# A change to a kernel

A Trainium2 kernel in raw Bass. Each change is traced through the code before it is run; then its result is given, and at the end why.

## The inputs

The reference program's inputs, by name, type and shape:

~~~text
x: float32 [16, 256, 128]
ctx_1024: float32 [16, 1601, 128]
g_xattn: float32 [2]
g_ffn: float32 [2]
L0_xattn_Wq: float32 [128, 128]
L0_xattn_bq: float32 [128]
L0_xattn_Wk: float32 [128, 128]
L0_xattn_bk: float32 [128]
L0_xattn_Wv: float32 [128, 128]
L0_xattn_bv: float32 [128]
L0_xattn_Wo: float32 [128, 128]
L0_xattn_bo: float32 [128]
L0_ffn_W1: float32 [8, 128, 512]
L0_ffn_b1: float32 [8, 512]
L0_ffn_W2: float32 [8, 512, 128]
L0_ffn_b2: float32 [8, 128]
L0_ffn_Wr: float32 [128, 8]
L0_ffn_br: float32 [8]
L1_xattn_Wq: float32 [128, 128]
L1_xattn_bq: float32 [128]
L1_xattn_Wk: float32 [128, 128]
L1_xattn_bk: float32 [128]
L1_xattn_Wv: float32 [128, 128]
L1_xattn_bv: float32 [128]
L1_xattn_Wo: float32 [128, 128]
L1_xattn_bo: float32 [128]
L1_ffn_W_qkv: float32 [128, 384]
L1_ffn_b_qkv: float32 [384]
L1_ffn_W_gate: float32 [128, 8]
L1_ffn_b_gate: float32 [8]
L1_ffn_W_experts: float32 [8, 128, 128]
L1_ffn_b_experts: float32 [8, 128]
~~~

## The kernel

This version passes the check below. Parts that the changes do not touch are left out, as marked.

~~~python
import numpy as np
import concourse.bass as bass
import concourse.mybir as mybir
from concourse.alu_op_type import AluOpType as ALU
from contextlib import ExitStack
F32 = mybir.dt.float32
BF16 = mybir.dt.bfloat16
U32 = mybir.dt.uint32
I32 = mybir.dt.int32
ACT = mybir.ActivationFunctionType
AX = mybir.AxisListType
B, S, D = 16, 256, 128
NK = 1601
H, HD = 16, 8
P = 128
QT = S // P
G, HG = 4, 4
E, FF = 8, 512
PT = FF // P
TOPK = 32
NC = -(-NK // P)
KC = 24
KCUT = [round(c * NK / KC) for c in range(KC + 1)]
BANK = 512
SCALE = float(1.0 / np.sqrt(HD))
EPS = 1e-5
NEG = -3.0e38
STEEP = 2.0 ** 66
GUARD = 60.0 / SCALE
ROUND = 2.0 ** -21
KPART = (0, 0, 0, 1, 1, 2)
QPART = (0, 1, 2, 0, 1, 0)
NT = len(KPART)
ROWS = NT * HD
ROWX = ROWS + 3
NG = B * G
KB = 4
QBUF = (2, 3)
def chunk(n, c):
    return min(P, n - c * P)
def flat(x):
    return x[:, :, :].rearrange("p t d -> p (t d)")
SIGNAL = dict(
    w_k=("wide_full", 1), w_v=("wide_full", 1), w_q=("wide_full", 1), u_q=("wide_full", 1), z_qk=("wide_full", 1),
    v_w1=("wide_full", 1), z_moe=("wide_full", 1), c1=("wide_full", 1), s_z=("wide_full", 1), s_0=("wide_full", 1),
    s_1=("wide_full", 1), cut_add=("cut_added", 1), n0=("score_full", 1), z_score=("score_full", 1),
    ln_turn=("small_full", 1), row_turn=("small_full", 1), u_turn=("small_full", 1), o_turn=("small_full", 1),
    o_proj=("small_full", 1), route=("small_full", 1), v_w2=("small_full", 1), z_v=("small_full", 1),
    flag=("small_full", 1), b_o=("small_full", 1), pv=("pv_done", 1), pv_z=("pv_done", 1),
    w_k_out=("wide_done", 1), w_v_out=("wide_done", 1), w_q_out=("wide_done", 1), u_q_out=("wide_done", 1),
    z_qk_out=("wide_done", 1), v_gelu=("wide_done", 1), z_moe_out=("wide_done", 1), c1_out=("wide_done", 1),
    exp_z=("wide_done", 1), exp_0=("wide_done", 1), exp_1=("wide_done", 1), cut=("cut_done", 1),
    ln_copy=("turned", 1), row_minus=("turned", 1), o_copy=("turned", 1), z_v_out=("turned", 1),
    route_exp=("route_exp_done", 1), gates=("gates_done", 1), att_copy=("att_out", 1),
    ln_stats=("normed", 1), ln_aggr=("normed", 2), ln_scale=("normed", 1), n0_max=("score_max", 1),
    z_max=("score_max", 1), n0_all=("n0_ready", 1), check=("checked", 2), least=("least_done", 5),
    o_norm=("o_done", 2), x_add=("x_done", 1), route_best=("routed", 4), route_pick=("routed", 6),
    v_add=("v_added", 1), z_add=("z_added", 8), b_o_add=("b_o_done", 1), zero_u=("u_zero", 1),
    ln_pow=("pow_done", 1), mark=("marked", 2), split=("split_done", 4), shift=("shift_done", 4),
)
ORDER = dict(
    pe="""
        cut_add c1 pv.1 n0 c1 pv.1 c1 row_turn.0 c1 s_1 n0 s_1 n0 cut_add n0 cut_add w_k.1 pv.1 s_1*2 pv.1 n0*2
        cut_add n0 cut_add s_1 pv.1 flag s_1 pv.1 cut_add n0 cut_add n0 c1 pv.1 c1 pv.1 c1 n0 c1 n0 s_1 s_0 n0 cut_add
        n0 pv.1 s_0 w_v.1 u_turn.1 s_0 pv.0 s_0 n0 pv.0 s_0 flag n0 s_0 pv.0 n0 s_0 pv.0 o_turn.1 c1 pv.0 c1 n0 pv.0
        c1 n0 pv.0 row_turn.1 c1 s_0 o_proj.1 w_v.1 s_0 n0 pv.0 s_0 n0 s_0 pv.0 n0 s_0 pv.0 s_0 ln_turn.z pv.0 n0
        s_1*2 pv.0 flag n0 pv.0 cut_add z_v cut_add c1 n0 u_turn.0 n0 pv.1 c1 pv.1 c1 n0 o_turn.0 c1 w_v.1 route.z
        z_qk n0 z_qk n0 s_1*2 o_proj.0 cut_add n0 cut_add w_v.1 s_1 pv.1 s_1 pv.1 cut_add n0 cut_add n0 flag z_moe c1
        pv.1*2 n0 c1 n0 ln_turn.v c1*2 route.v s_1*2 n0 cut_add n0 cut_add n0 z_moe row_turn.0 s_1 pv.1*2 s_1 z_score
        n0 cut_add flag cut_add c1 pv.1 z_score c1 pv.1 w_k.0 v_w1*2 n0 z_score s_1 v_w2 s_1 cut_add n0 z_score v_w2
        cut_add c1 n0 pv.1 n0 flag c1 pv.1 s_1 n0 row_turn.2 c1 n0 cut_add row_turn.1 n0*2 v_w1*2 pv.1 n0*2 c1 v_w2
        w_v.0 s_0 v_w2 s_0*2 pv.0 flag n0*2 c1 pv.0 u_turn.1 s_0*2 pv.0 n0*2 ln_turn.w c1 pv.0 v_w1*2 pv.0 n0*2 s_0
        v_w2 s_0 n0*2 w_k.0 pv.0 s_0 c1 v_w2 s_0 c1 pv.0*2 n0 s_0 pv.0 s_0 n0 z_score v_w1*2 pv.0*2 flag n0 z_score
        s_0 v_w2 w_q n0 s_0 pv.0 s_z v_w2 s_z c1 pv.0 z_score n0 s_1*2 pv_z*2 cut_add u_turn.0 cut_add z_score n0 c1
        pv.1 w_v.0 s_1 pv.1 s_1 u_turn.2 cut_add n0*2 cut_add row_turn.2 n0 c1 pv.1 n0 c1 pv.1 s_1 ln_turn.u s_1 n0*2
        cut_add row_turn.0 n0 cut_add z_score c1 pv.1 w_k.0 c1 pv.1 n0 s_1 z_score s_1 flag cut_add n0 cut_add z_score
        u_q pv.1 c1 s_1 pv.1 n0 z_score s_1 cut_add n0*2 row_turn.2 cut_add c1 pv.1 n0 w_v.0 s_1 pv.1 s_1 n0*2
        cut_add*2 n0 c1 pv.1 n0 c1 pv.1 s_1 n0 flag s_z cut_add n0 row_turn.1 c1 pv.1 s_z n0 c1 pv_z w_k.0 s_0 pv_z
        s_0 u_turn.1 s_0 n0*2 c1 pv.0*2 s_0 u_turn.2 s_0 pv.0 c1 pv.0 n0 s_0 pv.0 s_0 n0*2 s_0 flag pv.0 w_v.0 s_0
        pv.0 c1 pv.0 n0 c1 pv.0 s_0 n0 s_0 n0 s_0 pv.0 z_score s_0 pv.0 s_z pv.0 s_z pv.0 c1 n0 z_score s_1*2 pv_z*2
        cut_add u_turn.0 cut_add n0 z_score c1 pv.1 flag n0 s_1 pv.1 s_1 u_turn.2 cut_add z_score n0 cut_add c1 pv.1
        n0 c1 pv.1 s_1 row_turn.2 n0 s_1 n0 cut_add n0 cut_add c1 pv.1 c1 pv.1 s_1 n0*2 s_1 row_turn.0 cut_add n0*2
        cut_add s_1 pv.1 n0 s_1 pv.1 cut_add flag n0*2 cut_add w_k.1 pv.1 c1 pv.1 c1 n0 s_1 n0 s_1 cut_add n0 cut_add
        n0 c1 pv.1 c1 pv.1 s_1 n0 s_z n0 cut_add n0 s_z flag pv.1 s_0 n0 s_0 pv_z*2 c1 u_turn.1 c1 n0 s_0 c1 pv.0
        row_turn.1 pv.0 w_k.1 s_0 u_turn.2 s_0 pv.0 c1 pv.0 n0 s_0 pv.0 s_0 n0*2 s_0 pv.0 s_0 pv.0 n0 s_0 pv.0 s_0
        pv.0 flag s_0 pv.0 s_0 pv.0 c1 n0 pv.0 c1 n0 pv.0 c1 s_1 n0 u_turn.0 s_1 n0 cut_add n0 cut_add n0 c1 pv.1
        w_k.1 s_1 pv.1 s_1 n0*2 cut_add n0 cut_add s_1 pv.1 n0 s_1 flag pv.1 cut_add n0""",
    act="""
        exp_1*2 c1_out*4 row_minus.0 cut*2 exp_1*2 w_k_out.1 cut*2 exp_1*2 cut*2 exp_1*2 c1_out*4 cut exp_1 exp_0
        att_copy.1 exp_0 w_v_out.1 exp_0*5 c1_out*2 o_copy.1 c1_out row_minus.1 c1_out exp_0 w_v_out.1 exp_0*5
        ln_copy.z cut*2 att_copy.0 exp_1 z_v_out exp_1 c1_out*3 o_copy.0 c1_out w_v_out.1 z_qk_out*2 route_exp.z cut*2
        exp_1*2 w_v_out.1 cut*2 exp_1*2 z_moe_out c1_out*2 ln_copy.v c1_out*2 cut*2 exp_1*2 route_exp.v z_moe_out cut
        row_minus.0 cut exp_1*2 c1_out*2 w_k_out.0 v_gelu*2 cut*2 exp_1*2 c1_out*2 cut row_minus.2 exp_1 c1_out
        row_minus.1 v_gelu*2 c1_out att_copy.1 w_v_out.0 exp_0*3 c1_out exp_0*2 ln_copy.w c1_out v_gelu*2 exp_0*2
        w_k_out.0 exp_0 c1_out exp_0 c1_out exp_0*2 v_gelu*2 exp_0 w_q_out exp_0 exp_z*2 c1_out att_copy.0 cut*2 exp_1
# ... lines 96 to 128 left out
    sp="""
# ... lines 130 to 141 left out
LAG = dict(
# ... lines 143 to 163 left out
    sp={
        "k_scan.1": 59, "k_att.0": 36, "rows_out.0": 9, "rows_in.0": 9, "k_scan.0": 30, "split_out.w_k.1": 9,
        "q_in.1": 14, "k_att.1": 64, "rows_out.1": 16, "rows_in.1": 16, "q_in.0": 7, "split_out.z_qk": 10,
        "ctx_in.0": 1, "kq_in": 20, "split_out.w_k.0": 4, "rows_out.2": 20, "rows_in.2": 20, "split_out.w_q": 1,
        "split_out.u_q": 3, "ctx_in.1": 2, "x_out": 5, "x_in": 0},
)
class Timetable:
    def __init__(self):
        self.steps = {e: [] for e in ORDER}
        self.value, self.rings = {}, {}
    def settle(self):
        for engine, steps in self.steps.items():
            total = {}
            for name, key in steps:
                if name in SIGNAL:
                    sem, n = SIGNAL[name]
                    total[sem] = total.get(sem, 0) + n
                    assert (name, key) not in self.value, (name, key)
                    self.value[name, key] = total[sem]
    def number(self, engine, ring, names):
        taken = [(name, key) for name, key in self.steps[engine] if name in names]
        self.rings[ring] = {x: n for n, x in enumerate(taken)}
        return taken
    def after(self, name, *key):
        return self.value[name, key]
    def before(self, name, *key):
        return self.value[name, key] - SIGNAL[name][1]
    def turn(self, ring, name, *key):
        return self.rings[ring][name, key]
def streams():
    groups, batches = range(NG), range(B)
    S_ = {}
    def of(word, name, keys):
        S_[word] = [(name, key) for key in keys]
    for l in range(2):
        for name in ("w_k", "w_k_out", "w_v", "w_v_out"):
            of(f"{name}.{l}", name, [(l, b, k) for b in batches for k in range(4)])
        of(f"ctx_in.{l}", "ctx_in", [(l, b) for b in batches])
        for name in ("split", "split_out"):
            of(f"{name}.w_k.{l}", name, [("w_k", l, b, k) for b in batches for k in range(4)])
        for name in ("o_turn", "o_copy", "o_proj"):
            of(f"{name}.{l}", name, [(l, b) for b in batches])
        of(f"pv.{l}", "pv", [(l, g, c) for g in groups for c in range(NC)])
        of(f"q_in.{l}", "q_in", [(l, g) for g in groups])
        of(f"k_scan.{l}", "k_scan", [(l, g, hh) for g in groups for hh in range(HG)])
        of(f"k_att.{l}", "k_att", [(l, g, kb) for g in groups for kb in range(-(-NC // KB))])
        for name in (f"s_{l}", f"exp_{l}"):
            of(name, name, [(g, c) for g in groups for c in range(NC)])
    for name in ("cut", "cut_add"):
        of(name, name, [(g, c) for g in groups for c in range(NC)])
    for l in range(3):
        for name in ("row_turn", "row_minus", "shift", "rows_out", "rows_in", "u_turn", "o_norm", "att_copy"):
            of(f"{name}.{l}", name, [(l, g) for g in groups])
    for name in ("n0", "n0_max"):
        of(name, name, [(g, hh, n) for g in groups for hh in range(HG) for n in range(8)])
    for name in ("c1", "c1_out"):
        of(name, name, [(g, n, c) for g in groups for n in range(QT * HG) for c in range(2)])
    of("rank", "rank", [(n, part) for n in range(QT * HG * NG + 1) for part in range(4)])
    of("mark", "mark", [(n,) for n in range(QT * HG * NG)])
    for name in ("flag", "check"):
        of(name, name, [(g, hh) for g in groups for hh in range(HG)])
    for name in ("n0_all", "least", "kq_in"):
        of(name, name, [(g,) for g in groups])
    for name in ("z_score", "z_max"):
        of(name, name, [(g, h) for g in groups for h in range(HG)])
    for name in ("s_z", "exp_z", "pv_z"):
        of(name, name, [(g, c) for g in groups for c in range(QT)])
    for kind in "wvuz":
        for name in ("ln_stats", "ln_aggr", "ln_pow", "ln_scale", "ln_turn", "ln_copy"):
            of(f"{name}.{kind}", name, [(kind, b) for b in batches])
    for kind in "vz":
        for name in ("route", "route_best", "route_exp", "route_pick"):
            of(f"{name}.{kind}", name, [(kind, b) for b in batches])
    for name in ("w_q", "w_q_out", "u_q", "u_q_out", "z_v", "z_v_out", "x_in", "x_out"):
        of(name, name, [(b,) for b in batches])
    for name in ("z_qk", "z_qk_out", "z_moe", "z_moe_out", "z_add"):
        of(name, name, [(b, n) for b in batches for n in range(2)])
    for src in ("w_q", "u_q"):
        for name in ("split", "split_out"):
            of(f"{name}.{src}", name, [(src, b) for b in batches])
    for name in ("split", "split_out"):
        of(f"{name}.z_qk", name, [("z_qk", b, n) for b in batches for n in range(2)])
    for name in ("v_w1", "v_gelu", "v_w2", "v_add"):
        of(name, name, [(b, e) for b in batches for e in range(E)])
    for kind in "01vz":
        of(f"x_add.{kind}", "x_add", [(kind, b) for b in batches])
    return S_
ONCE = dict(pe={"w_q": [("b_o", (0,)), ("b_o", (1,))]}, act={"w_q_out": [("gates", ())]},
            dve={"ln_scale.w": [("b_o_add", (0,)), ("b_o_add", (1,))]}, pool={}, sp={})
def timetable():
    T, kinds = Timetable(), streams()
    T.steps["dve"].append(("zero_u", ()))
    for engine, order in ORDER.items():
        words = []
        for word in order.split():
            word, _, times = word.partition("*")
            words += [word] * int(times or 1)
        met = {word: -LAG[engine][word] for word in words}
        ends = [(kinds[word], LAG[engine][word], words.count(word)) for word in met]
        for _ in range(max(-(-(len(steps) + lag) // each) for steps, lag, each in ends)):
            for word in words:
                n, steps = met[word], kinds[word]
                met[word] += 1
                if 0 <= n < len(steps):
                    T.steps[engine].append(steps[n])
                if n == 0:
                    T.steps[engine].extend(ONCE[engine].get(word, ()))
    T.settle()
    return T
class Queue:
    def __init__(self, engine):
        self.engine, self.known = engine, {}
    def wait_ge(self, sem, value):
        if self.known.get(sem.num, 0) < value:
            self.known[sem.num] = value
            self.engine.wait_ge(sem, value)
class Memory:
    pass
def build(nc, a, out):
    T = timetable()
    after, before, turn = T.after, T.before, T.turn
    T.number("pe", "wide", ("w_k", "w_v", "w_q", "u_q", "z_qk", "v_w1", "z_moe", "c1", "s_z", "s_0", "s_1"))
    drains = T.number("act", "wide_out", ("w_k_out", "w_v_out", "w_q_out", "u_q_out", "z_qk_out", "v_gelu", "z_moe_out",
                                          "c1_out", "exp_z", "exp_0", "exp_1"))
    DRAIN = dict(w_k="w_k_out", w_v="w_v_out", w_q="w_q_out", u_q="u_q_out", z_qk="z_qk_out", v_w1="v_gelu",
                 z_moe="z_moe_out", c1="c1_out", s_z="exp_z", s_0="exp_0", s_1="exp_1")
    assert [(DRAIN[name], key) for name, key in T.rings["wide"]] == drains
    T.number("pe", "score", ("n0", "z_score"))
    T.number("dve", "score_out", ("n0_max", "z_max"))
    assert [(dict(n0="n0_max", z_score="z_max")[n], k) for n, k in T.rings["score"]] == list(T.rings["score_out"])
    weighings = T.number("pe", "pv", ("pv_z", "pv"))
    T.number("act", "prob", ("exp_z", "exp_0", "exp_1"))
    EXP = {"pv_z": lambda g, c: ("exp_z", (g, c)), "pv": lambda l, g, c: ("exp_%d" % l, (g, c))}
    assert [EXP[n](*k) for n, k in weighings] == list(T.rings["prob"])
    T.number("act", "below", ("cut",))
    hids = T.number("act", "hid", ("v_gelu", "z_moe_out"))
    copies = T.number("act", "att", ("att_copy",))
    norms = T.number("dve", "norm", ("ln_scale",))
    assert norms == [("ln_scale", k) for n, k in T.steps["dve"] if n == "ln_stats"]
    T.number("pool", "split", ("split",))
    k_atts, ctxs = (T.number("sp", n, (n,)) for n in ("k_att", "ctx_in"))
    smalls = T.number("pe", "small", ("b_o", "ln_turn", "row_turn", "u_turn", "o_turn", "o_proj", "route", "v_w2", "z_v",
                                      "flag"))
    ctx = ExitStack()
    with ctx, nc.allow_non_contiguous_dma(reason="small strided parts of weights and biases"):
        def sb(name, shape, dt=F32):
            return ctx.enter_context(nc.sbuf_tensor(name, shape, dt))
        def psum(name, n):
            return ctx.enter_context(nc.psum_tensor(name, [P, n], F32))
        def dram(name, shape, dt=F32):
            return nc.dram_tensor(name, shape, dt).ap()
# ... lines 315 to 317 left out
        m.iota8, m.half, m.gates = sb("iota8", [P, E]), sb("half", [P, QT]), sb("gates", [P, 4])
# ... lines 319 to 325 left out
        b_o = [m.b_rows[64:65, l * D:(l + 1) * D] for l in range(2)]
# ... lines 327 to 335 left out
        m.k_scan = [[sb(f"k_scan{l}_{n}", [P, NK], BF16) for n in range(2)] for l in range(2)]
        m.k_att = [sb(f"k_att{n}", [P, HG, KB * P], BF16) for n in range(3)]
        m.kq_self = [(sb(f"k_self{n}", [P, HG, S], BF16), sb(f"q_self{n}", [P, HG, S], BF16)) for n in range(2)]
# ... lines 339 to 372 left out
        def semaphore(name):
            return ctx.enter_context(nc.semaphore(name))
        m.sem = {name: semaphore(name) for name in sorted({s for s, _ in SIGNAL.values()})}
        sem = m.sem
        cand_done, ranked, redo = semaphore("cand_done"), semaphore("ranked"), semaphore("redo")
        consts, filled, m.set_up = semaphore("consts_done"), semaphore("ones_filled"), semaphore("zeros_set")
        sem["z_summed"], blanked = semaphore("z_summed"), semaphore("zero_rows_set")
        prep_in, weights_in = semaphore("prep_weights_in"), semaphore("weights_in")
        x_in = [semaphore(f"x_in{n}") for n in range(5)]
        ctx_in, x_out = semaphore("ctx_in"), semaphore("x_out")
        split_out = [semaphore(f"split_out{n}") for n in range(2)]
        q_in = [[semaphore(f"q{l}_in{n}") for n in range(QBUF[l])] for l in range(2)]
        k_scan_in = [[semaphore(f"k_scan{l}_in{n}") for n in range(2)] for l in range(2)]
        rows_out = [semaphore(f"rows{l}_out") for l in range(3)]
        k_att_in = [semaphore(f"k_att_in{n}") for n in range(3)]
        kq_in = [semaphore(f"kq_self_in{n}") for n in range(2)]
# ... lines 389 to 411 left out
        ALL_PREP, ALL_LOADS = 16 * len(prep_loads), 16 * len(loads)
# ... lines 413 to 432 left out
        def stored(name, key):
            n = turn("split", "split", name, *key)
            return split_out[n % 2], 96 * (n // 2 + 1)
        def scan_tile(g, n):
            return HG * QT * g + n
        STAGES = dict(w=0, v=0, u=1, z=1)
        many_reg = nc.vector.alloc_register("many_reg")
        with nc.Block() as block:
            @block.tensor
            def _(tensor):
                q = Queue(tensor)
                def fill(name, *key):
                    n = turn("wide", name, *key)
                    if n >= 2:
                        q.wait_ge(sem["wide_done"], n - 1)
                    return wide[n % 2]
                def claim(name, *key):
                    n = turn("small", name, *key)
                    if n:
                        drain, of = small_drain(*smalls[n - 1])
                        if drain == "route_best":
                            q.wait_ge(sem["routed"], before(drain, *of) + 1)
                        elif drain == "check":
                            q.wait_ge(sem["checked"], before(drain, *of) + 1)
                        else:
                            q.wait_ge(sem[SIGNAL[drain][0]], after(drain, *of))
                    return small
                def turned(ps, src):
                    for t in range(QT):
                        r = tensor.transpose(ps[:, t * P:(t + 1) * P], src(t), m.ident[:, :])
                    r.then_inc(sem["small_full"], 1)
                q.wait_ge(consts, 1)
                q.wait_ge(sem["u_zero"], 1)
                tensor.matmul(att[:, 0:S], m.u[:, 0:P], m.u[:, :], start=True, stop=True)
                for name, key in T.steps["pe"]:
# ... lines 468 to 489 left out
                    elif name == "ln_turn":
                        kind, b = key
                        ps = claim(name, *key)
                        q.wait_ge(sem["normed"], after("ln_scale", kind, b))
                        turned(ps, lambda t: m.xn[:, t, :])
                    elif name in ("w_q", "u_q", "z_qk"):
# ... lines 496 to 501 left out
                    elif name == "n0":
                        g, hh, n = key
                        i = turn("score", name, *key)
                        if n == 0:
                            kn = HG * g + hh
                            q.wait_ge(k_scan_in[0][kn % 2], 16 * (kn // 2 + 1))
                            q.wait_ge(q_in[0][g % QBUF[0]], 32 * (g // QBUF[0]) + 16)
                        if i >= 2:
# ... lines 510 to 515 left out
                    elif name == "c1":
# ... lines 517 to 519 left out
                        if qt == 0 and c == 0:
                            kn = HG * g + hh
                            q.wait_ge(k_scan_in[1][kn % 2], 16 * (kn // 2 + 1))
                            q.wait_ge(q_in[1][g % QBUF[1]], 32 * (g // QBUF[1]) + 16)
                        a0, wd = c * 2 * BANK, min(2 * BANK, NK - c * 2 * BANK)
# ... lines 525 to 539 left out
                    elif name in ("s_0", "s_1"):
# ... lines 541 to 544 left out
                        if c % KB == 0:
                            q.wait_ge(k_att_in[kn % 3], 16 * (kn // 3 + 1))
                        if c == 0:
                            q.wait_ge(landed, 32 * (g // QBUF[l] + 1))
# ... lines 549 to 602 left out
                    elif name == "o_turn":
                        l, b = key
                        ps = claim(name, *key)
                        q.wait_ge(sem["o_done"], after("o_norm", l, G * b + G - 1))
                        turned(ps, lambda t: m.o[l][:, t, :])
                    elif name == "o_proj":
                        l, b = key
                        ps = claim(name, *key)
                        q.wait_ge(sem["turned"], after("o_copy", l, b))
                        q.wait_ge(sem["b_o_done"], after("b_o_add", l))
                        for t in range(QT):
                            tensor.matmul(ps[:, t * D:(t + 1) * D], m.oT[:, t * P:(t + 1) * P], m.w_oT[:, l, :],
# ... lines 615 to 674 left out
                    elif name == "flag":
                        g, pair = key
                        ps = claim(name, *key)
                        q.wait_ge(sem["marked"], after("mark", scan_tile(g, 2 * pair + 1)))
                        tensor.matmul(ps[0:1, 0:QT * (KC + 1)], m.ones_col[:, :], flat(m.flag),
                                      start=True, stop=True).then_inc(sem["small_full"], 1)
            @block.scalar
            def _(scalar):
                q = Queue(scalar)
                def full(name, *key):
                    n = turn("wide", name, *key)
                    q.wait_ge(sem["wide_full"], n + 1)
                    return wide[n % 2]
                def prob(name, *key):
                    n = turn("prob", name, *key)
                    if n >= 3:
                        q.wait_ge(sem["pv_done"], n - 2)
                    return m.prob[n % 3]
                for name, key in T.steps["act"]:
                    if name == "gates":
                        q.wait_ge(weights_in, ALL_LOADS)
                        scalar.activation(m.gates[:, :], m.gates[:, :], ACT.Tanh).then_inc(sem["gates_done"], 1)
                    elif name in ("w_k_out", "w_q_out", "u_q_out", "z_qk_out"):
                        src = name[:-4]
# ... lines 699 to 726 left out
                    elif name == "row_minus":
                        l, g = key
                        q.wait_ge(sem["small_full"], after("row_turn", *key))
                        if g:
                            q.wait_ge(sem["shift_done"], after("shift", l, g - 1))
# ... lines 732 to 752 left out
                    elif name == "v_gelu":
# ... lines 754 to 756 left out
                        if n >= 2:
# ... lines 758 to 760 left out
                            else:
                                q.wait_ge(sem["z_added"], after("z_add", *of))
                        for k in range(PT):
                            i = scalar.activation(hid[:, k, :], ps[:, k * S:(k + 1) * S], ACT.Gelu_apprx_tanh,
                                                  bias=m.b_1[:, e, k:k + 1])
                        i.then_inc(sem["wide_done"], 1)
                    elif name == "z_moe_out":
# ... lines 768 to 771 left out
                        else:
                            q.wait_ge(sem["z_added"], after("z_add", *of))
                        scalar.activation(m.hid[n % 2][:, :, :].rearrange("p a b -> p (a b)"), ps[:, :],
                                          ACT.Copy).then_inc(sem["wide_done"], 1)
# ... lines 776 to 810 left out
            def _(vector):
# ... lines 812 to 827 left out
                def merge(tile, part):
# ... lines 829 to 832 left out
                    if part == 0:
                        q.wait_ge(cand_done, 4 * (tile + 1))
                        vector.max(cand[:, 0:8], lower).then_inc(ranked, 1)
                        yield
                        q.wait_ge(ranked, done + 1)
                        if tile >= 16:
                            q.wait_ge(sem["least_done"], after("least", tile // 8 - 2))
                        vector.max(best[0], upper).then_inc(ranked, 1)
                        yield
                    else:
                        q.wait_ge(ranked, done + 2 * part)
                        vector.match_replace(left, best[part - 1], upper if part == 1 else left, NEG).then_inc(ranked, 1)
                        yield
                        q.wait_ge(ranked, done + 2 * part + 1)
                        vector.max(best[part], left).then_inc(ranked, 1)
                        yield
                for name, key in T.steps["dve"]:
                    if name == "zero_u":
                        vector.memset(m.u[:, :], 0.0).then_inc(sem["u_zero"], 1)
                        for blank in (*m.q[0], *m.k_scan[0], *m.q[1], *m.k_scan[1]):
                            vector.memset(blank[:, :] if len(blank.shape) == 2 else flat(blank), 0.0)
                        for blank in (*m.k_att, *(x for pair in m.kq_self for x in pair)):
                            i = vector.memset(flat(blank), 0.0)
                        i.then_inc(blanked, 1)
                        q.wait_ge(blanked, 1)
                        for blank in (*m.k_att, *(x for x, _ in m.kq_self)):
                            i = vector.memset(blank[32:ROWX, :, :], 1.0)
                        i.then_inc(blanked, 1)
                    elif name == "b_o_add":
                        l, = key
                        q.wait_ge(sem["small_full"], after("b_o", l))
                        vector.tensor_tensor(b_o[l], small[64:65, l * D:(l + 1) * D], b_o[l],
                                             ALU.add).then_inc(sem["b_o_done"], 1)
                    elif name == "ln_stats":
                        kind, b = key
                        if kind == "w":
                            q.wait_ge(x_in[b % 5], 16 * (b // 5 + 1))
                        else:
                            q.wait_ge(sem["x_done"], after("x_add", dict(v="0", u="v", z="1")[kind], b))
                        q.wait_ge(sem["normed"], before(name, *key))
                        for t in range(QT):
                            i = vector.bn_stats(m.stats[:, t, :], m.x[b % 5][:, t, :])
                        i.then_inc(sem["normed"], 1)
                    elif name == "ln_aggr":
                        done = before(name, *key)
                        q.wait_ge(sem["normed"], done)
# ... lines 879 to 882 left out
                        vector.tensor_scalar_add(m.rstd[:, :], m.mv[:, :, 1], EPS).then_inc(sem["normed"], 1)
                    elif name == "ln_scale":
                        kind, b = key
                        q.wait_ge(sem["pow_done"], after("ln_pow", *key))
# ... lines 887 to 892 left out
                        i.then_inc(sem["normed"], 1)
                    elif name == "n0_max":
                        g, hh, n = key
                        qt, c = divmod(n, 4)
# ... lines 897 to 903 left out
                    elif name == "n0_all":
                        g, = key
                        q.wait_ge(sem["score_max"], after("n0_max", g, HG - 1, 7))
                        if g:
                            q.wait_ge(sem["small_full"], after("row_turn", 0, g - 1))
                        vector.tensor_reduce(m.mx[0][:, :], m.part[:, :, :], AX.X, ALU.max).then_inc(sem["n0_ready"], 1)
                    elif name == "z_max":
# ... lines 911 to 913 left out
                        if g and h == 0:
                            q.wait_ge(sem["small_full"], after("row_turn", 2, g - 1))
                        vector.tensor_reduce(m.mx[2][:, h * QT:(h + 1) * QT],
                                             score[i % 2][:, :].rearrange("p (q s) -> p q s", q=QT), AX.X,
# ... lines 918 to 927 left out
                    elif name == "check":
# ... lines 929 to 936 left out
                        with vector.If(vector.snap(many_reg, min_val=0, max_val=P) > 0):
                            vector.sem_clear(redo)
                            steps = 0
                            for n in range(QT):
# ... lines 941 to 943 left out
                                for i in range(1, TOPK // 8):
                                    vector.match_replace(s[:, :], best[i - 1], s[:, :], NEG).then_inc(redo, 1)
                                    steps += 1
                                    vector.wait_ge(redo, steps)
                                    vector.max(best[i], s[:, :]).then_inc(redo, 1)
                                    steps += 1
                                    vector.wait_ge(redo, steps)
                        vector.nop(nofuse=True).then_inc(sem["checked"], 1)
                    elif name == "least":
# ... lines 953 to 957 left out
                        if g:
                            q.wait_ge(sem["small_full"], after("row_turn", 1, g - 1))
                        vector.scalar_tensor_tensor(m.th[:, :], greatest, -1.0, greatest, ALU.mult,
                                                    ALU.max).then_inc(sem["least_done"], 1)
# ... lines 962 to 991 left out
                    elif name == "x_add":
# ... lines 993 to 1004 left out
                        elif kind == "v":
                            q.wait_ge(sem["v_added"], after("v_add", b, E - 1))
                            vector.scalar_tensor_tensor(flat(x), flat(m.r["v"].acc), m.gates[:, 2:3], flat(x), ALU.mult,
                                                        ALU.add).then_inc(sem["x_done"], 1)
                        else:
                            z = m.r["z"].acc
                            done = after("z_add", b, QT - 1)
                            q.wait_ge(sem["z_added"], done)
                            q.wait_ge(sem["o_done"], after("o_norm", 2, G * b + G - 1))
                            vector.tensor_tensor(flat(z), flat(z), flat(m.o[2]), ALU.add).then_inc(sem["z_summed"], 1)
                            q.wait_ge(sem["z_summed"], b + 1)
                            vector.scalar_tensor_tensor(flat(x), flat(z), m.gates[:, 3:4], flat(x), ALU.mult,
                                                        ALU.add).then_inc(sem["x_done"], 1)
                    elif name == "route_best":
# ... lines 1019 to 1021 left out
                        if b:
                            q.wait_ge(sem["routed"], after("route_pick", kind, b - 1))
                        vector.tensor_copy(flat(r.s), small[:, 0:QT * E]).then_inc(sem["routed"], 1)
                        q.wait_ge(sem["routed"], done + 1)
                        for t in range(QT):
# ... lines 1027 to 1035 left out
                    elif name == "route_pick":
# ... lines 1037 to 1040 left out
                        if b:
                            if kind == "v":
                                q.wait_ge(sem["v_added"], after("v_add", b - 1, E - 1))
                            else:
                                q.wait_ge(sem["z_added"], after("z_add", b - 1, QT - 1))
                        for k, dst in ((0, r.one), (1, r.two)):
                            for t in range(QT):
# ... lines 1048 to 1050 left out
                        q.wait_ge(sem["routed"], done + 2)
                        vector.tensor_tensor(flat(r.one), flat(r.one), flat(r.two), ALU.add).then_inc(sem["routed"], 1)
                        q.wait_ge(sem["routed"], done + 3)
                        whole = r.one if kind == "v" else r.e
# ... lines 1055 to 1061 left out
                    elif name == "v_add":
# ... lines 1063 to 1068 left out
                        elif e:
                            q.wait_ge(sem["v_added"], after("v_add", b, e - 1))
                        for t in range(QT):
                            y, w = small[:, t * D:(t + 1) * D], r.one[:, t, e:e + 1]
                            if e == 0:
                                i = vector.tensor_scalar(r.acc[:, t, :], y, w, None, ALU.mult)
                            else:
                                i = vector.scalar_tensor_tensor(r.acc[:, t, :], y, w, r.acc[:, t, :], ALU.mult, ALU.add)
                        i.then_inc(sem["v_added"], 1)
                    elif name == "z_add":
                        b, t = key
# ... lines 1080 to 1085 left out
                        for e in range(E):
# ... lines 1087 to 1089 left out
                            else:
                                q.wait_ge(sem["z_added"], done + e)
                                i = vector.scalar_tensor_tensor(r.acc[:, t, :], y[:, e * D:(e + 1) * D], w, r.acc[:, t, :],
                                                                ALU.mult, ALU.add)
                            i.then_inc(sem["z_added"], 1)
            @block.gpsimd
            def _(gpsimd):
# ... lines 1097 to 1116 left out
                for name, key in T.steps["pool"]:
# ... lines 1118 to 1151 left out
                    elif name == "shift":
                        l, g = key
                        done, minus, res, rows = before(name, *key), m.minus[l], m.res[l], m.shift[l]
                        q.wait_ge(sem["turned"], after("row_minus", *key))
                        if g:
                            q.wait_ge(rows_out[l], 16 * g)
                        gpsimd.tensor_copy(rows[:, 0, :], minus[:, :]).then_inc(sem["shift_done"], 1)
                        q.wait_ge(sem["shift_done"], done + 1)
                        gpsimd.tensor_tensor(res[:, :], minus[:, :], rows[:, 0, :],
                                             ALU.subtract).then_inc(sem["shift_done"], 1)
                        q.wait_ge(sem["shift_done"], done + 2)
                        gpsimd.tensor_copy(rows[:, 1, :], res[:, :]).then_inc(sem["shift_done"], 1)
                        q.wait_ge(sem["shift_done"], done + 3)
                        gpsimd.tensor_tensor(rows[:, 2, :], res[:, :], rows[:, 1, :],
                                             ALU.subtract).then_inc(sem["shift_done"], 1)
            @block.sync
            def _(sync):
                q = Queue(sync)
                def load_prep():
                    for dst, src in prep_loads:
                        sync.dma_start(dst, src).then_inc(prep_in, 16)
                def load_weights():
                    for dst, src in loads:
                        sync.dma_start(dst, src).then_inc(weights_in, 16)
                load_prep()
                for name, key in T.steps["sp"]:
                    if name == "x_in":
                        b, = key
                        if b >= 5:
                            q.wait_ge(x_out, 16 * (b - 4))
                        sync.dma_start(m.x[b % 5][:, :, :],
                                       a["x"][b, :, :].rearrange("(t p) d -> p t d", p=P)).then_inc(x_in[b % 5], 16)
                    elif name == "ctx_in":
                        l, b = key
                        n = turn("ctx_in", name, *key)
                        if n:
                            q.wait_ge(sem["wide_full"], after("w_v", *ctxs[n - 1][1], 3))
                            q.wait_ge(sem["wide_full"], after("w_k", *ctxs[n - 1][1], 3))
                        sync.dma_start(m.ctxT[:, :], a["ctx_1024"][b, :, :]).then_inc(ctx_in, 16)
                        if n == 0:
                            load_weights()
                    elif name == "split_out":
                        src, of = key[0], key[1:]
                        i = turn("split", "split", *key)
                        part = m.split[i % 2][1]
                        a0 = of[2] * BANK if src == "w_k" else 0
                        n = min(BANK, NK - a0) if src == "w_k" else S
                        if src == "w_k":
                            stack, parts = d.k_stack[of[0]][of[1]], KPART
                        elif src == "z_qk":
                            stack, parts = d.self_stack[of[1]][of[0]], (QPART, KPART)[of[1]]
                        else:
                            stack, parts = d.q_stack[STAGES[src[0]]][of[0]], QPART
                        q.wait_ge(sem["split_done"], after("split", *key))
                        for k in range(NT):
                            sync.dma_start(stack[k, :, :, a0:a0 + n].rearrange("j h s -> h j s"),
                                           part[:, parts[k], 0:n]).then_inc(split_out[i % 2], 16)
                    elif name == "q_in":
                        l, g = key
                        b, j = divmod(g, G)
                        q.wait_ge(blanked, 2)
                        q.wait_ge(*stored(*(("w_q", (b,)), ("u_q", (b,)))[l]))
                        if g >= QBUF[l]:
                            q.wait_ge(sem["wide_full"], after("s_%d" % l, g - QBUF[l], NC - 1))
                        sync.dma_start(m.q[l][g % QBUF[l]][0:ROWS, :, :], d.q_stack[l][b, :, :, j * HG:(j + 1) * HG, :]
                                       .rearrange("n j h s -> (n j) h s")).then_inc(q_in[l][g % QBUF[l]], 16)
                    elif name == "k_scan":
                        l, g, hh = key
                        b, kn = g // G, HG * g + hh
                        if kn % H == 0:
                            for k in range(4):
                                q.wait_ge(*stored("w_k", (l, b, k)))
                        if kn >= 2 and l == 0:
                            q.wait_ge(sem["score_full"], after("n0", (kn - 2) // HG, (kn - 2) % HG, 7))
                        elif kn >= 2:
                            q.wait_ge(sem["wide_full"], after("c1", (kn - 2) // HG, (kn - 2) % HG * QT + 1, 1))
                        sync.dma_start(m.k_scan[l][kn % 2][0:ROWS, :], d.k_stack[l][b, :, :, kn % H, :]
                                       .rearrange("n j s -> (n j) s")).then_inc(k_scan_in[l][kn % 2], 16)
                    elif name == "rows_out":
                        l, g = key
                        q.wait_ge(sem["shift_done"], after("shift", *key))
                        sync.dma_start(d.rows[l][g // G, :, g % G, :, :].rearrange("k a s -> a k s"),
                                       m.shift[l][:, :, :]).then_inc(rows_out[l], 16)
                    elif name == "rows_in":
                        l, g = key
                        if l < 2:
                            dst, landed = m.q[l][g % QBUF[l]], q_in[l][g % QBUF[l]]
                        else:
                            dst, landed = m.kq_self[g % 2][1], kq_in[g % 2]
                        q.wait_ge(rows_out[l], 16 * (g + 1))
                        sync.dma_start(dst[ROWS:ROWX, :, :].rearrange("k h s -> k (h s)"),
                                       d.rows[l][g // G, :, g % G, :, :].rearrange("k a s -> k (a s)")).then_inc(landed, 16)
                    elif name == "k_att":
                        l, g, kb = key
                        b, j = divmod(g, G)
                        n = turn("k_att", name, *key)
                        a0, wd = kb * KB * P, min(KB * P, NK - kb * KB * P)
                        q.wait_ge(blanked, 2)
                        for k in range(4):
                            q.wait_ge(*stored("w_k", (l, b, k)))
                        if n >= 3:
                            pl, pg, pb = k_atts[n - 3][1]
                            q.wait_ge(sem["wide_full"], after("s_%d" % pl, pg, min(KB * pb + KB, NC) - 1))
                        sync.dma_start(m.k_att[n % 3][0:ROWS, :, 0:wd], d.k_stack[l][b, :, :, j * HG:(j + 1) * HG, a0:a0 + wd]
                                       .rearrange("n j h s -> (n j) h s")).then_inc(k_att_in[n % 3], 16)
                    elif name == "kq_in":
                        g, = key
                        b, j = divmod(g, G)
                        k_self, q_self = m.kq_self[g % 2]
                        q.wait_ge(blanked, 2)
                        for n in range(2):
                            q.wait_ge(*stored("z_qk", (b, n)))
                        if g >= 2:
                            q.wait_ge(sem["wide_full"], after("s_z", g - 2, QT - 1))
                        for n, dst in ((1, k_self), (0, q_self)):
                            sync.dma_start(dst[0:ROWS, :, :], d.self_stack[n][b, :, :, j * HG:(j + 1) * HG, :]
                                           .rearrange("n j h s -> (n j) h s")).then_inc(kq_in[g % 2], 16)
                    elif name == "x_out":
                        b, = key
                        q.wait_ge(sem["x_done"], after("x_add", "z", b))
                        sync.dma_start(out[b, :, :].rearrange("(t p) d -> p t d", p=P), m.x[b % 5][:, :, :]).then_inc(x_out, 16)
                q.wait_ge(x_out, 16 * B)
_OUTS = [((B, S, D), "float32")]
def kernel(**inputs):
    import numpy as _np
    import concourse.bacc as _bacc
    from concourse import mybir as _mybir
    from concourse.bass_utils import run_bass_kernel_spmd as _run
    nc = _bacc.Bacc("TRN2", target_bir_lowering=False, num_devices=1)
    arrays, args = {}, {}
    for name in inputs:
# ... lines 1283 to 1289 left out
        args[name] = nc.dram_tensor(f"in_{name}_dram", v.shape, _mybir.dt.from_np(v.dtype), kind="ExternalInput").ap()
    outs = [nc.dram_tensor(f"out_{i}_dram", shape, _mybir.dt.from_np(_np.dtype(dtype)), kind="ExternalOutput").ap()
            for i, (shape, dtype) in enumerate(_OUTS)]
    build(nc, args, outs[0])
    r = _run(nc, [arrays], core_ids=[0])
    return r.results[0]["out_0_dram"]
~~~

## The check

Each version is built for the chip and then run in the instruction-level simulator with its race detector on. The run must end, and the outputs must be finite and agree with the reference within bounds. A version can fail by a data race, a semaphore race, a deadlock, NaN or inf, wrong values, a read of memory that it has not written, or a refusal by the build. The simulator fills memory that was never written with NaN and refuses most reads of bytes that still belong to an earlier tile.

## Change 1, to the kernel above

~~~diff
--- before.py
+++ after.py
@@ -55,7 +55,7 @@
     ln_stats=("normed", 1), ln_aggr=("normed", 2), ln_scale=("normed", 1), n0_max=("score_max", 1),
     z_max=("score_max", 1), n0_all=("n0_ready", 1), check=("checked", 2), least=("least_done", 5),
     o_norm=("o_done", 2), x_add=("x_done", 1), route_best=("routed", 4), route_pick=("routed", 6),
-    v_add=("v_added", 1), z_add=("z_added", 8), b_o_add=("b_o_done", 1), zero_u=("u_zero", 1),
+    v_add=("v_added", 1), z_add=("z_added", 8), b_o_add=("b_o_done", 1), zero_u=("u_zero", 1), zero_rest=("rest_zero", 1),
     ln_pow=("pow_done", 1), mark=("marked", 2), split=("split_done", 4), shift=("shift_done", 4),
 )
 ORDER = dict(
@@ -248,8 +248,8 @@
     for kind in "01vz":
         of(f"x_add.{kind}", "x_add", [(kind, b) for b in batches])
     return S_
-ONCE = dict(pe={"w_q": [("b_o", (0,)), ("b_o", (1,))]}, act={"w_q_out": [("gates", ())]},
-            dve={"ln_scale.w": [("b_o_add", (0,)), ("b_o_add", (1,))]}, pool={}, sp={})
+ONCE = dict(pe={"row_turn.0": [("b_o", (0,)), ("b_o", (1,))]}, act={"row_minus.0": [("gates", ())]},
+            dve={"ln_scale.w": [("zero_rest", ())], "o_norm.0": [("b_o_add", (0,)), ("b_o_add", (1,))]}, pool={}, sp={})
 def timetable():
     T, kinds = Timetable(), streams()
     T.steps["dve"].append(("zero_u", ()))
@@ -849,15 +849,17 @@
                 for name, key in T.steps["dve"]:
                     if name == "zero_u":
                         vector.memset(m.u[:, :], 0.0).then_inc(sem["u_zero"], 1)
-                        for blank in (*m.q[0], *m.k_scan[0], *m.q[1], *m.k_scan[1]):
-                            vector.memset(blank[:, :] if len(blank.shape) == 2 else flat(blank), 0.0)
-                        for blank in (*m.k_att, *(x for pair in m.kq_self for x in pair)):
-                            i = vector.memset(flat(blank), 0.0)
+                        for blank in (*m.q[0], *m.k_scan[0]):
+                            i = vector.memset(flat(blank) if len(blank.shape) > 2 else blank[:, :], 0.0)
                         i.then_inc(blanked, 1)
-                        q.wait_ge(blanked, 1)
+                    elif name == "zero_rest":
+                        for blank in (*m.q[1], *m.k_scan[1], *m.k_att, *(x for pair in m.kq_self for x in pair)):
+                            i = vector.memset(flat(blank) if len(blank.shape) > 2 else blank[:, :], 0.0)
+                        i.then_inc(blanked, 1)
+                        q.wait_ge(blanked, 2)
                         for blank in (*m.k_att, *(x for x, _ in m.kq_self)):
                             i = vector.memset(blank[32:ROWX, :, :], 1.0)
-                        i.then_inc(blanked, 1)
+                        i.then_inc(sem["rest_zero"], 1)
                     elif name == "b_o_add":
                         l, = key
                         q.wait_ge(sem["small_full"], after("b_o", l))
@@ -1173,7 +1175,6 @@
                 def load_weights():
                     for dst, src in loads:
                         sync.dma_start(dst, src).then_inc(weights_in, 16)
-                load_prep()
                 for name, key in T.steps["sp"]:
                     if name == "x_in":
                         b, = key
@@ -1189,7 +1190,7 @@
                             q.wait_ge(sem["wide_full"], after("w_k", *ctxs[n - 1][1], 3))
                         sync.dma_start(m.ctxT[:, :], a["ctx_1024"][b, :, :]).then_inc(ctx_in, 16)
                         if n == 0:
-                            load_weights()
+                            load_prep()
                     elif name == "split_out":
                         src, of = key[0], key[1:]
                         i = turn("split", "split", *key)
@@ -1209,7 +1210,7 @@
                     elif name == "q_in":
                         l, g = key
                         b, j = divmod(g, G)
-                        q.wait_ge(blanked, 2)
+                        q.wait_ge(*((blanked, 1) if l == 0 else (sem["rest_zero"], 1)))
                         q.wait_ge(*stored(*(("w_q", (b,)), ("u_q", (b,)))[l]))
                         if g >= QBUF[l]:
                             q.wait_ge(sem["wide_full"], after("s_%d" % l, g - QBUF[l], NC - 1))
@@ -1227,6 +1228,8 @@
                             q.wait_ge(sem["wide_full"], after("c1", (kn - 2) // HG, (kn - 2) % HG * QT + 1, 1))
                         sync.dma_start(m.k_scan[l][kn % 2][0:ROWS, :], d.k_stack[l][b, :, :, kn % H, :]
                                        .rearrange("n j s -> (n j) s")).then_inc(k_scan_in[l][kn % 2], 16)
+                        if (l, kn) == (0, 1):
+                            load_weights()
                     elif name == "rows_out":
                         l, g = key
                         q.wait_ge(sem["shift_done"], after("shift", *key))
@@ -1246,7 +1249,7 @@
                         b, j = divmod(g, G)
                         n = turn("k_att", name, *key)
                         a0, wd = kb * KB * P, min(KB * P, NK - kb * KB * P)
-                        q.wait_ge(blanked, 2)
+                        q.wait_ge(sem["rest_zero"], 1)
                         for k in range(4):
                             q.wait_ge(*stored("w_k", (l, b, k)))
                         if n >= 3:
@@ -1258,7 +1261,7 @@
                         g, = key
                         b, j = divmod(g, G)
                         k_self, q_self = m.kq_self[g % 2]
-                        q.wait_ge(blanked, 2)
+                        q.wait_ge(sem["rest_zero"], 1)
                         for n in range(2):
                             q.wait_ge(*stored("z_qk", (b, n)))
                         if g >= 2:
~~~

### Trace

1. The hunks in order.
   - `SIGNAL` gains `zero_rest=("rest_zero", 1)`, which adds a semaphore.
   - `ONCE` on pe moves `b_o` 0 and 1 from behind the first `w_q` to behind the first `row_turn.0`. On act, `gates` moves from `w_q_out` to `row_minus.0`. On dve, `ln_scale.w` now carries `zero_rest`, and both `b_o_add` move behind the first `o_norm.0`.
   - The vector memsets split: `q[0]` and `k_scan[0]` first (`blanked` 1); then `q[1]`, `k_scan[1]`, `k_att`, `kq_self` (`blanked` 2); then the ones rows (`rest_zero` 1).
   - sp drops `load_prep()` before its loop, calls it at the first `ctx_in`, and calls `load_weights()` after `k_scan` (0, 1).
   - `q_in` waits `blanked` 1 for l = 0 and `rest_zero` 1 for l = 1. `k_att` and `kq_in` wait `rest_zero` 1.

2. The new name first. `m.sem` is built from `{s for s, _ in SIGNAL.values()}`, so `sem["rest_zero"]` exists. `settle` gives `zero_rest` the value 1, and its only increment is on the last ones memset. The waits for 1 agree.

3. Do the two `blanked` values still mean what the waits take them to mean? `zero_u` increments once, on the last memset of `q[0]` and `k_scan[0]`, giving 1. `zero_rest` increments on the last zero memset, giving 2, and `q.wait_ge(blanked, 2)` stands before the ones. `Queue.known` on the vector side holds no earlier value for `blanked`, so the wait is emitted. The Trainium skill (VectorE page) states that DRAIN alone does not make a same-engine read-after-write safe; here this wait separates zeros from ones on the same bytes. Only the last memset carries the increment; the PSUM page states that the ScalarE, VectorE and GpSimd queues are strict FIFO. The shape branch picks `flat` for three-dimensional tensors and `[:, :]` for `k_scan` and any other two-dimensional one. Legal.

4. `k_scan` carries no zero wait of its own. Can the DMA into `k_scan[1]` run ahead of its later memset? sp waits block its queue. `k_scan.1` has lag 59. With 16 heads a batch and the printed pe order holding one batch per period, that is round 3 of the period (59 = 3*16 + 11). `k_att.0` has lag 36, four blocks a group and 16 a batch: round 2, place 4. `k_att` (0, 0, 0) waits `rest_zero` 1 a whole period before `k_scan` (1, 0, 0). For `rows_in.2` (lag 20, 4 a batch) the round is 5, and `rows_in.1` (lag 16) falls in round 4; both are behind that wait as well. Ordered by the earlier wait on the same queue.

5. `k_scan.0`, lag 30, is round 1, place 14, and `q_in.0`, lag 7, is round 1, place 3. Which comes first inside the period rests on sp lines left out (130 to 141). If `q_in.0` comes first, `blanked` 1 covers both. Left open, with no finding.

6. The loads. `load_prep()` now follows the first `ctx_in` on the same queue; `load_weights()` follows `k_scan` (0, 0, 1), as `kn = HG * g + hh` = 1. `gates` waits `weights_in` at `ALL_LOADS`, behind `row_minus` (0, 0) on act. That step needs `row_turn` (0, 0), which needs `n0` of group 0 and therefore `k_scan` 0 to 3, so the loads have been issued by then. Which other pe or pool steps wait `weights_in` or `prep_in` is in left-out lines; no guess is made.

7. `zero_rest` behind `ln_scale` (w, 0): this needs only x_in of batch 0 and the pow step. `x_in` has sp lag 0. Nothing it needs sits behind a `rest_zero` wait, so that chain runs.

8. Now the moved `b_o` pair. The timetable code reads `T.steps[engine].append(steps[n])`, then at `n == 0` extends with the `ONCE` list. On pe the list becomes `row_turn` (0, 0), `b_o` 0, `b_o` 1, later steps. On dve it becomes `o_norm` (0, 0), `b_o_add` 0, `b_o_add` 1. `b_o` is in the `small` ring: `smalls = T.number("pe", "small", ("b_o", "ln_turn", "row_turn", "u_turn", ...))`. There is one `small` buffer, and every claim with n above 0 waits for the drain of the claim before it.

9. Which step drains `b_o`? `small_drain` is left out, but the printed reader of `b_o`'s result is `vector.tensor_tensor(b_o[l], small[64:65, l * D:(l + 1) * D], b_o[l], ALU.add)`, in `b_o_add`, with signal `b_o_done`. No other printed step reads those columns. `claim` therefore waits `b_o_done` at 1 for the claim after `b_o` 0, and at 2 for the claim after `b_o` 1. Even if `b_o` 1 shared the buffer with `b_o` 0 without waiting, the claim that follows the pair has to wait for both adds.

10. When can dve reach `b_o_add` 0? Only after `o_norm` (0, 0) on the same in-order engine. What does `o_norm` (0, 0) need? Its body falls in left-out lines. The printed names leave one chain: `att_copy` fills `m.u` from `att`, `u_turn` (a `small_full` signal) turns it into `small`, and `o_norm` produces `m.o[l]`, which `o_turn` reads after `after("o_norm", l, G * b + G - 1)`. `u_turn` has no other consumer in `SIGNAL`, so `o_norm` (0, 0) waits `small_full` of `u_turn` (0, 0).

11. Where is `u_turn` (0, 0) on pe relative to the pair? `row_turn` (0, 0) feeds `row_minus`, `shift`, `rows_out` and `rows_in`. The line `q.wait_ge(landed, 32 * (g // QBUF[l] + 1))` at `s_0` with c = 0 needs the 16 of `rows_in` beside the 16 of `q_in`. Scores of group 0 therefore follow `row_turn` (0, 0), then `pv`, then `att_copy` (0, 0), then `u_turn` (0, 0). So `u_turn` (0, 0) is issued after `b_o` 0 and `b_o` 1 on pe.

12. The cycle by hand: `row_turn` (0, 0) is claimed and drained; `b_o` 0 fills `small`. The next claim (`b_o` 1, or at the latest the first small step after it) waits `b_o_done`. pe stops there, so `u_turn` (0, 0) is never issued. dve reaches `o_norm` (0, 0) and waits `small_full` from `u_turn` (0, 0). `b_o_add` 0 stands behind that wait. Before the change `b_o_add` sat behind `ln_scale` (w, 0), which needs nothing after `b_o` on pe. Each side now holds the other.

13. Could the first `o_norm.0` word on dve lie ahead of the wait, letting the adds through? `n == 0` places the adds after the step itself, never before it. Could a second `small` buffer help? `claim` returns plain `small` and waits on `smalls[n - 1]`, a depth of one. Neither opens the cycle.

14. act's `gates` and the remaining waits (`kq_in`, `k_att`) add no cycle of their own from the printed lines.

15. Weighing: the zeroing split holds in the printed lines, with one place in the sp order unseen. The `b_o` move closes a cycle between TensorE and VectorE over the single `small` buffer, the same on every schedule, since both orders are fixed by the timetable. It rests on two unprinted bodies, `small_drain` for `b_o` and `o_norm`'s wait, whose printed surroundings leave little else. Forecast: the run stops with pe waiting on `b_o_done` and dve waiting on `small_full`, early in group 0, before any output is written.

Verdict before the run: it deadlocks (chance of passing: 6 in 100).

### Result

The version deadlocked.

~~~text
DeadlockException: Deadlock detected!
simulate(): machine quiescent with 15 timeline(s) still parked — deadlock:
  Core 0: PE waits for DVE, DVE waits for PE.
  The program has branches, so an instruction said to be still to come may never run.
  Core 0: PE is stuck at I-171 (Matmult, kernel.py:473): b_o_done (Sem101) is 0 and must be >= 1. DVE I-46044 (TensorTensor, kernel.py:866) would add 1, but comes 36 instructions after I-45979, where DVE is stuck; 1 more instruction would add to it.
  Core 0: DVE is stuck at I-45979 (TensorReduce, kernel.py:904): score_full (Sem116) is 37 and must be >= 38. PE I-173 (Matmult, kernel.py:513) would add 1, but comes 1 instruction after I-171, where PE is stuck; 2266 more instructions would add to it.
  Core 0: PL is stuck at I-86780 (EventSemaphore, just before kernel.py:1145): wide_done (Sem124) is 9 and must be >= 10. ACT I-34011 (Activa
~~~

## Trying a fix

Step 12 found this cycle: PE's I-171 is `b_o` 1 waiting for `b_o_done` 1. DVE stops before `o_norm` (0, 0), at `n0_max` (1, 0, 5): `score_full` 37 against 38, 32 + 6. The adds belong before that reduce. The PL/ACT text is cut.

~~~diff
--- before.py
+++ after.py
@@ -250,5 +250,5 @@
     return S_
 ONCE = dict(pe={"row_turn.0": [("b_o", (0,)), ("b_o", (1,))]}, act={"row_minus.0": [("gates", ())]},
-            dve={"ln_scale.w": [("zero_rest", ())], "o_norm.0": [("b_o_add", (0,)), ("b_o_add", (1,))]}, pool={}, sp={})
+            dve={"ln_scale.w": [("zero_rest", ())]}, pool={}, sp={})
 def timetable():
     T, kinds = Timetable(), streams()
@@ -269,4 +269,8 @@
                 if n == 0:
                     T.steps[engine].extend(ONCE[engine].get(word, ()))
+    pe, dve = T.steps["pe"], T.steps["dve"]
+    scored = next(key for name, key in pe[pe.index(("b_o", (1,))):] if name == "n0")
+    at = dve.index(("n0_max", scored))
+    dve[at:at] = [("b_o_add", (0,)), ("b_o_add", (1,))]
     T.settle()
     return T
~~~

The failed run shows VectorE reaching `n0_max` (1, 0, 5) with TensorE held at `b_o` 1, so both adds placed just before it need only `b_o` 0 and then `b_o` 1. `settle` recounts the values, and each add still waits `small_full`. The remaining risk is a second fault that the stop hid, in the delayed loads or in the split zeroing, whose readers are partly left out. A pass is likely. Chance of passing: 85 in 100.

The patched version passed the check.

The pass confirms that the adds, placed just before that reduce, open the cycle. It cures the fault and keeps the moves of zeroing and loads. The reduce needs no further TensorE step than before: the patch picks the first `n0` behind `b_o` 1, so the score that the reduce reads already stood behind both `b_o` products. The words "Step 12 found this cycle" hold only for the TensorE half. Calling I-171 `b_o` 1 and the stuck reduce `n0_max` (1, 0, 5) rested on left-out lines and lags; the run agrees but does not show them. The patched version was not run on a chip.

## Why change 1 failed

The rule comes from the code: each engine issues its timetable in order, so a wait must not need a step placed behind something it blocks. Before the change `b_o_add` followed `ln_scale` (w, 0) and `b_o` followed the first `w_q`, so the adds needed no later TensorE step. A chip would hang too: the waits and the in-order placement are in the program; this was not run on one.

The trace in hindsight. Step 8 and the TensorE half of step 12 decided it: `b_o_add` stands behind `o_norm` (0, 0) while PE waits on `b_o_done`. The cycle's DVE half is wrong. Step 12, "dve reaches `o_norm` (0, 0) and waits `small_full`": DVE stands earlier, at a score reduce that waits on `score_full`. Step 15, "dve waiting on `small_full`", is false likewise, and its "early in group 0" is likely false: the scores had likely reached group 1. The `u_turn` edge of steps 10 and 11 was never reached; step 10 rested on an unprinted body. The result confirms step 9's guess that `b_o_done` is the drain. Step 9's "No other printed step reads those columns" is false: `v_add` reads `small[:, t * D:(t + 1) * D]`, the same columns, though of other fills. Steps 5 and 6 rested on left-out lines; the patched version keeps the zeroing and load moves, so the simulator run closes them there.

To carry over. When the step that drains a claimed buffer or the step that fills it is moved on an in-order engine, list the waits that stand ahead of the drain. Check that none of them needs, directly or through another engine, a step that stands behind the claim which waits for that drain.
